# A change to a kernel

A Trainium2 kernel in raw Bass. Each change is traced through the code before it is run; then its result is given, and at the end why.

## The inputs

The reference program's inputs, by name, type and shape:

~~~text
x: float32 [32, 128, 128]
cond_1024: float32 [32, 128]
fside_Bx1x1024x16_0: float32 [32, 1, 128, 16]
itok_B_14_1018: int32 [32]
L0_cond_W_f: float32 [128, 128]
L0_cond_b_f: float32 [128]
L0_cond_W_i: float32 [128, 128]
L0_cond_b_i: float32 [128]
L0_cond_W_h: float32 [128, 128]
L0_cond_b_h: float32 [128]
L1_cond_W_router: float32 [8, 256]
L1_cond_router_bias: float32 [8]
L1_cond_s_w1: float32 [2, 256, 128]
L1_cond_s_w3: float32 [2, 256, 128]
L1_cond_s_w2: float32 [2, 128, 256]
L1_cond_r_w1: float32 [8, 128, 128]
L1_cond_r_w2: float32 [8, 128, 128]
L2_cond_W: float32 [128, 128]
L2_cond_fc_bias: float32 [128]
~~~

## The kernel

This version passes the check below. Parts that the changes do not touch are left out, as marked.

~~~python
import concourse.bass as bass
from concourse import mybir
from contextlib import ExitStack
B, S, D = 32, 128, 128
R = 16
E = 8
SHARED = 2
GB = 4
N = GB * S
GROUPS = B // GB
PAD = S + 1
EPS = 1e-8
KEEP = 0.8
BIG = 3.0e38
TINY = 1.2e-38
SU = SHARED * 2
# ... lines 17 to 23 stand in the diff
W1, W3, WR = 0, SU, 2 * SU
UPS = 2 * SU + E
X_CHUNKS = ((0, 1), (1, 2), (2, 3), (3, GROUPS))
TILE = 32
COND, BIASES, ROUTER = 0, B, B + 4
# ... lines 29 to 36 stand in the diff
    F32, F32R, I32 = mybir.dt.float32, mybir.dt.float32r, mybir.dt.int32
    ALU, ACT, AX = mybir.AluOpType, mybir.ActivationFunctionType, mybir.AxisListType
    gate_dram = nc.dram_tensor("gate_dram", [GROUPS, TILE, N], F32, kind="Internal").ap()
    with ExitStack() as ctx:
        def sb(name, shape, dt=F32):
            return ctx.enter_context(nc.sbuf_tensor(name, shape, dt))
        def sem(name):
            return ctx.enter_context(nc.semaphore(name))
        w_gate = sb("w_gate", [128, 3, 128])
        w_raw = sb("w_raw", [128, UPS, 128])
        w_hi = sb("w_hi", [128, UPS, 128], F32R)
# ... lines 48 to 51 left out
        x_hi = sb("x_hi", [128, N], F32R)
        x_lo = sb("x_lo", [128, N], F32R)
        down_hi = sb("down_hi", [128, NM, 128], F32R)
        down_lo = sb("down_lo", [128, NM, 128], F32R)
        lin_and_margin = sb("lin_and_margin", [128, 2 * S + E * E])
        w_lin = lin_and_margin[:, 0:2 * S]
        margin = lin_and_margin[:, 2 * S:].rearrange("p (e f) -> p e f", e=E)
        small = sb("small", [128, SMALL])
        router = small[:, ROUTER:ROUTER + 2 * TILE].rearrange("p (h e) -> p h e", h=2)
        cond = small[:, COND:COND + B]
        biases = small[:, BIASES:BIASES + 4]
        route_bias = small[:, ROUTE_BIAS:ROUTE_BIAS + E]
        index = small[:, INDEX:INDEX + 2]
        eps_col = sb("eps_col", [128, 1])
        ones = sb("ones", [128, 128])
        scan_mask = sb("scan_mask", [128, GB * PAD])
        tok_i = sb("tok_i", [128, B], I32)
        tok_f = sb("tok_f", [128, B])
        keep = sb("keep", [128, B])
        all_zero = sb("all_zero", [128, B])
        hit_a = sb("hit_a", [128, B])
        hit_b = sb("hit_b", [128, B])
# ... lines 74 to 79 stand in the diff
        gate_sum = sb("gate_sum", [128, N])
        log_sum = inv_sum = gate_sum
        forget_norm = sb("forget_norm", [128, N])
        inp_cand = sb("inp_cand", [128, N])
        new_info = sb("new_info", [128, N])
        rate = sb("rate", [128, GB * PAD])
        carry = sb("carry", [128, GB * PAD])
        pad_one = sb("pad_one", [128, GB * PAD])
        suffix = sb("suffix", [128, GB * PAD])
        decay = sb("decay", [128, GB * PAD])
        x_decay = sb("x_decay", [128, N])
# ... lines 91 to 105 stand in the diff
        silu = [sb(f"silu{p}", [128, N]) for p in range(2)]
        h_shared = sb("h_shared", [128, SU, N])
        h_gated = [sb(f"h_gated{p}", [128, N]) for p in range(NH)]
        gated_hi = [sb(f"gated_hi{p}", [128, N], F32R) for p in range(NM)]
        gated_lo = [sb(f"gated_lo{p}", [128, N], F32R) for p in range(NM)]
        x2 = sb("x2", [128, N])
        v_in = [sb(f"v_in{p}", [GB * R, 128]) for p in range(2)]
        u_in = [sb(f"u_in{p}", [GB * R, N]) for p in range(2)]
        w_eff = [sb(f"w_eff{p}", [128, N]) for p in range(2)]
        x3 = sb("x3", [128, N])
        scaling, retained = x2, x3
        x2_gain = hidden
        out_sb = sb("out_sb", [128, N])
        two_banks = ctx.enter_context(nc.psum_tensor("two_banks", [128, 2, N], F32))
        bank = [two_banks[:, 0, :]] + [ctx.enter_context(nc.psum_tensor(f"bank{i}", [128, N], F32)) for i in range(1, 7)]
        ACC, ROUTE, LINEAR = bank[5], bank[6], two_banks[:, 1, :]
        ROWS, PAIR = 2 * R, 2 * S
        PAIRS = ((bank[1], bank[2]), (bank[3], bank[4]), (bank[0], bank[1]), (bank[2], bank[3]))
        GATE_BANKS = (bank[4], bank[0], bank[1])
        FIRST_GATES = ((bank[4], bank[0], bank[3]), (bank[1], bank[2], ACC))
        EARLY_GATES = ((bank[3], bank[4], ACC), (bank[0], LINEAR, ROUTE))
        FIRST_ROUTE = bank[0]
        def gate_banks(g):
            return EARLY_GATES[g - 1] if g < 3 else GATE_BANKS
# ... lines 130 to 136 stand in the diff
        LAST = (LINEAR, bank[6], bank[0], bank[1])
        wg_loaded, small_loaded, consts_loaded = sem("wg_loaded"), sem("small_loaded"), sem("consts_loaded")
        tok_loaded = sem("tok_loaded")
        s1_loaded, s3_loaded, r1_loaded = sem("s1_loaded"), sem("s3_loaded"), sem("r1_loaded")
        down_loaded = sem("down_loaded")
        x_loaded = [sem(f"x{c}_loaded") for c in range(len(X_CHUNKS))]
        v_loaded = [sem(f"v_loaded{p}") for p in range(2)]
        u_loaded = [sem(f"u_loaded{p}") for p in range(2)]
        gate_stored = sem("gate_stored")
        gates_loaded = [[sem(f"gates_loaded{p}{q}") for q in range(E // 2)] for p in range(2)]
        out_stored = sem("out_stored")
        pool_ready, pads_ready, padding_ready = sem("pool_ready"), sem("pads_ready"), sem("padding_ready")
        keep_ready = sem("keep_ready")
        setup_step, cond_routed, route_cond_ready = sem("setup_step"), sem("cond_routed"), sem("route_cond_ready")
# ... lines 151 to 162 left out
        route_mm, score_rows_ready, score_ready = sem("route_mm"), sem("score_rows_ready"), sem("score_ready")
        gate_step, gates_T_ready = sem("gate_step"), sem("gates_T_ready")
        shared_mm, silu_ready, h_shared_ready = sem("shared_mm"), sem("silu_ready"), sem("h_shared_ready")
        expert_mm, gelu_ready, h_gated_ready, down_mm = sem("expert_mm"), sem("gelu_ready"), sem("h_gated_ready"), sem("down_mm")
        first_lo_ready = sem("first_lo_ready")
        down_split, gated_hi_ready, gated_lo_ready = sem("down_split"), sem("gated_hi_ready"), sem("gated_lo_ready")
        x2_ready = sem("x2_ready")
        lowrank_mm, w_eff_ready, linear_mm = sem("lowrank_mm"), sem("w_eff_ready"), sem("linear_mm")
        act2_ready, x3_ready, out_ready = sem("act2_ready"), sem("x3_ready"), sem("out_ready")
        last_x2_ready, last_linear_mm, last_act2_ready = sem("last_x2_ready"), sem("last_linear_mm"), sem("last_act2_ready")
        x2_gain_ready, last_out_ready = sem("x2_gain_ready"), sem("last_out_ready")
        half_gates, half_forget, half_inp, half_cand = sem("half_gates"), sem("half_forget"), sem("half_inp"), sem("half_cand")
        half_sum, half_log, half_inv, half_norm = sem("half_sum"), sem("half_log"), sem("half_inv"), sem("half_norm")
        half_new, half_ret, half_cum = sem("half_new"), sem("half_ret"), sem("half_cum")
# ... lines 177 to 182 stand in the diff
            return slice(h * 2 * PAD, (h + 1) * 2 * PAD)
        def pair_of(t, h):
            return t[:].rearrange("p (b s) -> p b s", b=GB)[:, 2 * h:2 * h + 2]
        def part(h, first, second):
            return (first, second)[h]
        def cols(g):
            return slice(g * N, (g + 1) * N)
        def seq(t):
            return t[:].rearrange("p (b s) -> p b s", b=GB)
        def backwards(t):
            return t[:, ::-1]
        @block.sync
        def _(sp):
            def load_x(c):
                a, b = X_CHUNKS[c]
                sp.dma_start(x_all[:, a * N:b * N], xT[:, a * N:b * N]).then_inc(x_loaded[c], 16)
# ... lines 199 to 203 left out
            def spread_gates(g):
# ... lines 205 to 209 left out
                for q in range(E // 2):
                    pair = gate_dram[g, 2 * q:2 * q + 2].rearrange("e t -> (e t)")
                    sp.dma_start(gates[g % 2][:, 2 * q * N:2 * (q + 1) * N],
# ... lines 213 to 231 left out
            for g in range(2, GROUPS):
                store(g - 2)
                if g + 1 < GROUPS:
                    load_lowrank(g + 1)
                spread_gates(g)
            store(GROUPS - 2)
            for h in range(2):
                sp.wait_ge(last_out_ready, h + 1)
                start = (GROUPS - 1) * N + h * HALF
                sp.dma_start(outT[:, start:start + HALF], x3[:, h * HALF:(h + 1) * HALF]).then_inc(out_stored, 16)
            sp.wait_ge(out_stored, 16 * (GROUPS + 1))
        @block.scalar
        def _(act):
            def load_table(name):
                nc.scalar.preload_act_table_set(name)
            def first_sigmoids(h):
                act.wait_ge(part(h, half_gates, gates_mm), 1)
                nc.scalar.activation(forget[0][:, side(h)], FIRST_GATES[h][0][:, 0:HALF], ACT.Sigmoid, bias=biases[:, 0:1])\
                    .then_inc(part(h, half_forget, forget_ready), 1)
                act.wait_ge(part(h, half_gates, gates_mm), 2)
                nc.scalar.activation(inp[:, side(h)], FIRST_GATES[h][1][:, 0:HALF], ACT.Sigmoid, bias=biases[:, 1:2])\
                    .then_inc(part(h, half_inp, inp_ready), 1)
            def sigmoids(g):
# ... lines 255 to 257 left out
                nc.scalar.activation(forget[g % 2][:], gate_banks(g)[0][:], ACT.Sigmoid, bias=biases[:, 0:1])\
# ... lines 259 to 262 left out
                nc.scalar.activation(inp_of(g)[:], gate_banks(g)[1][:], ACT.Sigmoid, bias=biases[:, 1:2]).then_inc(inp_ready, 1)
            def first_logs(h):
                act.wait_ge(part(h, half_sum, gate_sum_ready), 1)
                nc.scalar.activation(log_sum[:, side(h)], gate_sum[:, side(h)], ACT.Ln, bias=eps_col[:, 0:1])\
                    .then_inc(part(h, half_log, log_sum_ready), 1)
            def first_inverses(h):
                act.wait_ge(part(h, half_log, log_sum_ready), 1)
                nc.scalar.activation(inv_sum[:, side(h)], log_sum[:, side(h)], ACT.Exp, scale=-1.0)\
                    .then_inc(part(h, half_inv, inv_sum_ready), 1)
            def inverses(g):
                act.wait_ge(gate_sum_ready, g + 1)
                nc.scalar.activation(log_sum[:], gate_sum[:], ACT.Ln, bias=eps_col[:, 0:1]).then_inc(log_sum_ready, 1)
                act.wait_ge(log_sum_ready, g + 1)
                nc.scalar.activation(inv_sum[:], log_sum[:], ACT.Exp, scale=-1.0).then_inc(inv_sum_ready, 1)
            def first_retentions(h):
                act.wait_ge(part(h, half_norm, forget_norm_ready), 1)
                nc.scalar.activation(pair_of(log_ret, h)[:, :, 1:PAD], pair_of(forget_norm, h), ACT.Ln, bias=eps_col[:, 0:1])\
                    .then_inc(part(h, half_ret, log_ret_ready), 1)
            def first_scalings(h):
                act.wait_ge(part(h, half_cum, log_cum_ready), 1)
                for j in range(2 * h, 2 * h + 2):
                    last = nc.scalar.activation(scaling[:, j * S:(j + 1) * S], log_cum[:, j * PAD:j * PAD + S], ACT.Exp,
                                                scale=-1.0, bias=log_cum[:, j * PAD + S:(j + 1) * PAD])
                last.then_inc(part(h, half_scaling, scaling_ready), 1)
                nc.scalar.activation(pair_of(retained, h), pair_of(log_cum, h)[:, :, 1:PAD], ACT.Exp)\
                    .then_inc(part(h, half_retained, retained_ready), 1)
# ... lines 289 to 299 stand in the diff
            def silus(g):
                for s in range(SU):
                    k = SU * g + s
                    act.wait_ge(shared_mm, k + 1)
                    if k >= 2:
                        act.wait_ge(h_shared_ready, k - 1)
                    nc.scalar.activation(silu[s % 2][:], PAIRS[s][0][:], ACT.Silu).then_inc(silu_ready, 1)
                    if s == 1 and g >= 2:
                        output(g - 2)
                    if s == 1 and g == 0:
# ... lines 310 to 316 left out
            def x_high(g):
                act.wait_ge(x_loaded[len(X_CHUNKS) - 1], 16)
                if g > APART:
                    act.wait_ge(gates_mm, 3 * g)
                nc.scalar.activation(x_hi[:], x_all[:, cols(g)], ACT.Copy).then_inc(x_hi_ready, 1)
            def gated_high(g, i):
                k = E * g + MIDDLE[i]
# ... lines 324 to 327 left out
            def linear(g):
# ... lines 329 to 331 left out
                for j in range(GB):
                    last = nc.scalar.activation(LINEAR[:, j * S:(j + 1) * S], LINEAR[:, j * S:(j + 1) * S], ACT.Gelu,
                                                bias=bias2[:, GB * g + j:GB * g + j + 1])
                last.then_inc(act2_ready, 1)
            def output(g):
# ... lines 337 to 341 left out
                for j in range(GB):
                    last = nc.scalar.activation(out_sb[:, j * S:(j + 1) * S], x3[:, j * S:(j + 1) * S], ACT.Copy,
                                                scale=gain[:, GB * g + j:GB * g + j + 1])
                last.then_inc(out_ready, 1)
            load_table("sigmoid_and_others")
# ... lines 347 to 353 left out
            load_table("natural_log_exp_and_others")
            first_logs(0)
            first_logs(1)
            first_inverses(0)
            first_inverses(1)
            first_retentions(0)
            first_retentions(1)
            first_scalings(0)
            first_scalings(1)
            load_table("sigmoid_and_others")
            sigmoids(1)
            sigmoids(2)
            scores(0)
# ... lines 367 to 373 stand in the diff
                if g == 0:
                    load_table("natural_log_exp_and_others")
                    inverses(1)
                if 1 <= g < GROUPS - 2:
                    load_table("sigmoid_and_others")
                    sigmoids(g + 2)
                load_table("gelu_and_others")
                if g >= 1 and APART <= g + 3 < GROUPS:
                    x_high(g + 3)
                for e in range(E):
# ... lines 384 to 386 left out
                    if e - 1 in MIDDLE and g >= 1:
                        gated_high(g, MIDDLE.index(e - 1))
                    if e == 5 and g == 0:
                        act.wait_ge(down_loaded, 32)
                        nc.scalar.activation(down_hi[:], w_down[:, SU + MIDDLE[0]:SU + MIDDLE[0] + NM], ACT.Copy)\
                            .then_inc(down_split, 1)
                    if e == 6 and g == 0 and APART == 3:
                        x_high(3)
                    if e == 7 and g == 0:
                        nc.scalar.activation(w_gate_hi[:], w_gate[:], ACT.Copy).then_inc(gate_weight_split, 1)
                    if e == 2 and g >= 1 and nxt:
                        split_x1(g + 1)
                    if e == 4 and g == 0:
                        act.wait_ge(s1_loaded, 16)
                        act.wait_ge(s3_loaded, 16)
                        nc.scalar.activation(w_hi[:, W1:WR, :], w_raw[:, W1:WR, :], ACT.Copy).then_inc(shared_split, 1)
# ... lines 403 to 409 stand in the diff
                act.wait_ge(last_linear_mm, j + 1)
                column = GB * (GROUPS - 1) + j
                nc.scalar.activation(LAST[j][:, 0:S], LAST[j][:, 0:S], ACT.Gelu, bias=bias2[:, column:column + 1])\
                    .then_inc(last_act2_ready, 1)
        @block.gpsimd
        def _(pool):
            nc.gpsimd.memset(ones[:], 1.0).then_inc(pool_ready, 1)
            nc.gpsimd.memset(gate_cols[:], 0.0).then_inc(padding_ready, 1)
            def new_infos(g):
                pool.wait_ge(inv_sum_ready, g + 1)
                pool.wait_ge(inp_cand_ready, g + 1)
# ... lines 421 to 427 stand in the diff
                pool.wait_ge(new_info_ready, g + 1)
                pool.wait_ge(scaled_cum_ready, g)
                nc.gpsimd.tensor_tensor(seq(scaled)[:, :, 1:PAD], seq(suffix)[:, :, 1:PAD], seq(new_info), ALU.mult)\
                    .then_inc(scaled_ready, 1)
            def add_x(g):
                pool.wait_ge(decay_ready, g)
                if g >= 2:
                    pool.wait_ge(x1_ready, g)
                    pool.wait_ge(scaled_cum_ready, g + 1)
                nc.gpsimd.tensor_tensor(seq(x_decay), seq(decay)[:, :, 1:PAD], seq(x_all[:, cols(g)]), ALU.add)\
                    .then_inc(x_decay_ready, 1)
            def split_x1(g):
                pool.wait_ge(x1_hi_ready, g + 1)
                nc.gpsimd.tensor_tensor(x1_lo[g % 2][:], x1[g % 2][:], x1_hi[g % 2][:].bitcast(F32), ALU.subtract)\
                    .then_inc(x1_lo_ready, 1)
            def gate_total(g):
# ... lines 444 to 447 left out
                nc.gpsimd.tensor_tensor(gate_sum[:], forget[g % 2][:], inp_of(g)[:], ALU.add).then_inc(gate_sum_ready, 1)
            def first_low(g):
                k = E * g + MIDDLE[0]
# ... lines 451 to 453 left out
                nc.gpsimd.tensor_tensor(gated_lo[0][:], h_gated[k % NH][:], gated_hi[0][:].bitcast(F32), ALU.subtract)\
# ... lines 455 to 457 left out
            for g in range(GROUPS - 1):
                new_infos(g + 1)
                scale(g + 1)
                add_x(g + 1)
                if g + 2 < GROUPS:
# ... lines 463 to 466 left out
            first_low(GROUPS - 1)
        @block.vector
        def _(dve):
            tt = nc.vector.tensor_tensor
            def normalize(g):
                dve.wait_ge(inv_sum_ready, g + 1)
                tt(forget_norm[:], forget[g % 2][:], inv_sum[:], ALU.mult).then_inc(forget_norm_ready, 1)
                dve.wait_ge(forget_norm_ready, g + 1)
                nc.vector.tensor_scalar(seq(rate)[:, :, 1:PAD], seq(forget_norm), EPS, None, ALU.add).then_inc(rate_ready, 1)
            def suffix_product(g):
                dve.wait_ge(rate_ready, g)
                dve.wait_ge(scaled_ready, g)
                nc.vector.tensor_tensor_scan(backwards(suffix), backwards(rate), backwards(pad_one), 1.0, ALU.mult, ALU.add)\
                    .then_inc(suffix_ready, 1)
            def decay_product(g):
                nc.vector.tensor_copy(seq(carry)[:, :, 0:1], cond[:, GB * g:GB * (g + 1)].unsqueeze(2)).then_inc(carry_ready, 1)
                dve.wait_ge(carry_ready, g)
                dve.wait_ge(x_decay_ready, g - 1)
                nc.vector.tensor_tensor_scan(decay[:], rate[:], carry[:], 0.0, ALU.mult, ALU.add).then_inc(decay_ready, 1)
            def first_total(h):
                dve.wait_ge(part(h, half_forget, forget_ready), 1)
                dve.wait_ge(part(h, half_inp, inp_ready), 1)
                tt(gate_sum[:, side(h)], forget[0][:, side(h)], inp[:, side(h)], ALU.add)\
                    .then_inc(part(h, half_sum, gate_sum_ready), 1)
            def first_candidates(h):
                dve.wait_ge(part(h, half_gates, gates_mm), 3)
                nc.vector.scalar_tensor_tensor(inp_cand[:, side(h)], FIRST_GATES[h][2][:, 0:HALF], biases[:, 2:3],
                                               inp[:, side(h)], ALU.add, ALU.mult)\
                    .then_inc(part(h, half_cand, inp_cand_ready), 1)
            def first_normalize(h):
                dve.wait_ge(part(h, half_inv, inv_sum_ready), 1)
                tt(forget_norm[:, side(h)], forget[0][:, side(h)], inv_sum[:, side(h)], ALU.mult)\
                    .then_inc(part(h, half_norm, forget_norm_ready), 1)
            def first_news(h):
                dve.wait_ge(part(h, half_cand, inp_cand_ready), 1)
                tt(new_info[:, side(h)], inp_cand[:, side(h)], inv_sum[:, side(h)], ALU.mult)\
                    .then_inc(part(h, half_new, new_info_ready), 1)
            def first_retention(h):
                dve.wait_ge(part(h, half_ret, log_ret_ready), 1)
                nc.vector.tensor_tensor_scan(log_cum[:, padded(h)], scan_mask[:, padded(h)], log_ret[:, padded(h)], 0.0,
                                             ALU.mult, ALU.add).then_inc(part(h, half_cum, log_cum_ready), 1)
            def first_scale(h):
                dve.wait_ge(part(h, half_scaling, scaling_ready), 1)
                dve.wait_ge(part(h, half_new, new_info_ready), 1)
                tt(pair_of(scaled, h)[:, :, 1:PAD], pair_of(scaling, h), pair_of(new_info, h), ALU.mult)\
                    .then_inc(part(h, half_scaled, scaled_ready), 1)
            def first_scaled_sum(h):
                dve.wait_ge(part(h, half_scaled, scaled_ready), 1)
                nc.vector.tensor_tensor_scan(scaled_cum[:, padded(h)], scan_mask[:, padded(h)], scaled[:, padded(h)], 0.0,
                                             ALU.mult, ALU.add).then_inc(part(h, half_scaled_cum, scaled_cum_ready), 1)
            def first_hidden_state(h):
                dve.wait_ge(part(h, half_scaled_cum, scaled_cum_ready), 1)
                dve.wait_ge(part(h, half_retained, retained_ready), 1)
                for j in range(2 * h, 2 * h + 2):
                    last = nc.vector.scalar_tensor_tensor(
                        hidden[:, j * S:(j + 1) * S], retained[:, j * S:(j + 1) * S], cond[:, j:j + 1],
                        scaled_cum[:, j * PAD + 1:(j + 1) * PAD], ALU.mult, ALU.add)
                last.then_inc(part(h, half_hidden, hidden_ready), 1)
            def first_residual1(h):
                dve.wait_ge(part(h, half_hidden, hidden_ready), 1)
                tt(x1[0][:, side(h)], hidden[:, side(h)], x_all[:, side(h)], ALU.add).then_inc(part(h, half_x1, x1_ready), 1)
            def scaled_sum(g):
                dve.wait_ge(scaled_ready, g + 1)
                nc.vector.tensor_tensor_scan(scaled_cum[:], scan_mask[:], scaled[:], 0.0, ALU.mult, ALU.add)\
                    .then_inc(scaled_cum_ready, 1)
            def residual1(g):
                dve.wait_ge(scaled_cum_ready, g + 1)
                dve.wait_ge(x_decay_ready, g)
                tt(seq(x1[g % 2]), seq(scaled_cum)[:, :, 1:PAD], seq(x_decay), ALU.add).then_inc(x1_ready, 1)
            def candidates(g):
# ... lines 537 to 542 left out
                nc.vector.scalar_tensor_tensor(cand_of(g)[:], gate_banks(g)[2][:], biases[:, 2:3], inp_of(g)[:],
                                               ALU.add, ALU.mult)\
                    .then_inc(inp_cand_ready, 1)
            def turn_scores(g):
                dve.wait_ge(score_rows_ready, g + 1)
                if g >= 1:
                    dve.wait_ge(gates_T_ready, g)
                nc.vector.transpose(score[:], score_rows[:]).then_inc(score_ready, 1)
            sc = score[:].rearrange("p (k c) -> p k c", c=TILE)[:, :, 0:E]
            gate_out = gate_cols[:].rearrange("p (k c) -> p k c", c=TILE)[:, :, 0:E]
            def wide(t):
                return t[:].unsqueeze(2).to_broadcast([128, GB, E])
            def per_expert(t):
                return t.unsqueeze(1).to_broadcast([128, GB, E])
            def gate_link(g, done):
                def link(ins, wait=True):
                    nonlocal done
# ... lines 560 to 598 stand in the diff
            def shared(g, s):
                k = SU * g + s
                dve.wait_ge(silu_ready, k + 1)
                nc.vector.scalar_tensor_tensor(h_shared[:, s, :], silu[s % 2][:], 1.0 / SHARED, PAIRS[s][1][:],
                                               ALU.mult, ALU.mult).then_inc(h_shared_ready, 1)
            def expert(g, e):
                k = E * g + e
                dve.wait_ge(gelu_ready, k + 1)
                if e % 2 == 0:
                    dve.wait_ge(gates_loaded[g % 2][e // 2], 16 * (g // 2 + 1))
                if k >= NH:
                    dve.wait_ge(down_mm, k - NH + 1)
                tt(h_gated[k % NH][:], UP[e][:], gates[g % 2][:, e * N:(e + 1) * N], ALU.mult).then_inc(h_gated_ready, 1)
            def x_low(g):
                if g == APART:
                    dve.wait_ge(gate_weight_split, 1)
                    tt(w_gate_lo[:], w_gate[:], w_gate_hi[:].bitcast(F32), ALU.subtract).then_inc(gate_weight_split, 1)
                dve.wait_ge(x_hi_ready, g - APART + 1)
                if g > APART:
                    dve.wait_ge(gates_mm, 3 * g)
                tt(x_lo[:], x_all[:, cols(g)], x_hi[:].bitcast(F32), ALU.subtract).then_inc(x_lo_ready, 1)
            def gated_low(g, i):
                k = E * g + MIDDLE[i]
                dve.wait_ge(gated_hi_ready, NM * (g - 1) + i + 1)
                if g >= 2:
                    dve.wait_ge(down_mm, k - E + 1)
                tt(gated_lo[i][:], h_gated[k % NH][:], gated_hi[i][:].bitcast(F32), ALU.subtract).then_inc(gated_lo_ready, 1)
            def residual2(g):
                dve.wait_ge(down_mm, E * (g + 1))
                if g >= 1:
                    dve.wait_ge(linear_mm, g)
                nc.vector.scalar_tensor_tensor(x2[:], ACC[:], 1.0 / 4, x1[g % 2][:], ALU.mult, ALU.add)\
                    .then_inc(x2_ready, 1)
            def effective(g):
                dve.wait_ge(lowrank_mm, 2 * g + 2)
                if g == 0:
                    dve.wait_ge(consts_loaded, 16)
                if g >= 2:
                    dve.wait_ge(linear_mm, g - 1)
                nc.vector.scalar_tensor_tensor(w_eff[g % 2][:].rearrange("p (h c) -> p h c", h=2), two_banks[:, :, 0:PAIR],
                                               1.0 / (D * R), w_lin[:].unsqueeze(1).to_broadcast([128, 2, PAIR]),
                                               ALU.mult, ALU.add).then_inc(w_eff_ready, 1)
            def residual3(g):
# ... lines 642 to 645 left out
                tt(x3[:], LINEAR[:], x2[:], ALU.add).then_inc(x3_ready, 1)
            setup = [0]
            def link(ins):
                setup[0] += 1
                ins.then_inc(setup_step, 1)
                dve.wait_ge(setup_step, setup[0])
# ... lines 652 to 654 left out
            link(nc.vector.memset(scan_mask[:], 1.0))
# ... lines 656 to 663 left out
            nc.vector.tensor_scalar(keep[:], cond, KEEP, None, ALU.is_lt).then_inc(keep_ready, 1)
            link(nc.vector.tensor_scalar(bias2[:], cond, biases[:, 3:4], None, ALU.add))
            assert setup[0] == BIAS_STEP, setup
            dve.wait_ge(tok_loaded, 16)
            link(nc.vector.tensor_copy(tok_f[:], tok_i[:]))
            nc.vector.tensor_scalar(hit_a[:], tok_f[:], index[:, 0:1], None, ALU.is_equal)
            link(nc.vector.tensor_scalar(hit_b[:], tok_f[:], index[:, 1:2], None, ALU.is_equal))
            link(tt(hit_a[:], hit_a[:], hit_b[:], ALU.add))
            first_total(0)
            first_total(1)
            first_candidates(0)
            first_candidates(1)
# ... lines 676 to 681 stand in the diff
            first_news(0)
            first_retention(0)
            first_news(1)
            first_retention(1)
            first_scale(0)
            first_scaled_sum(0)
            first_scale(1)
            first_hidden_state(0)
            first_residual1(0)
            first_scaled_sum(1)
            first_hidden_state(1)
            first_residual1(1)
            candidates(1)
            def first_x1_low():
                dve.wait_ge(x1_hi_ready, 1)
                tt(x1_lo[0][:], x1[0][:], x1_hi[0][:].bitcast(F32), ALU.subtract).then_inc(x1_lo_ready, 1)
            def shared_low(first, past):
                dve.wait_ge(shared_split, 1)
                pairs = [t[:, W1:WR, :].rearrange("p (h s) c -> p h s c", h=2)[:, :, first:past, :]
                         for t in (w_lo, w_raw, w_hi)]
                tt(pairs[0], pairs[1], pairs[2].bitcast(F32), ALU.subtract).then_inc(shared_split, 1)
            def routed_low():
                dve.wait_ge(routed_split, 1)
                tt(w_lo[:, WR:UPS, :], w_raw[:, WR:UPS, :], w_hi[:, WR:UPS, :].bitcast(F32), ALU.subtract)\
                    .then_inc(routed_split, 1)
            def down_low():
                dve.wait_ge(down_split, 1)
                tt(down_lo[:], w_down[:, SU + MIDDLE[0]:SU + MIDDLE[0] + NM], down_hi[:].bitcast(F32), ALU.subtract)\
                    .then_inc(down_split, 1)
            def mask_gain():
                link(tt(hit_b[:], all_zero[:], hit_a[:], ALU.mult))
                link(tt(gain[:], hit_b[:], keep[:], ALU.max))
                nc.vector.tensor_scalar(gain[:], gain[:], 1.0, None, ALU.add).then_inc(keep_ready, 1)
                dve.wait_ge(keep_ready, 2)
                assert setup[0] == SETUP_STEPS, setup
            def first_step():
                turn_scores(0)
                compare(0)
# ... lines 720 to 733 left out
                expert(0, 1)
                decay_product(1)
                expert(0, 2)
                expert(0, 3)
                scaled_sum(1)
                expert(0, 4)
                residual1(1)
                expert(0, 5)
                expert(0, 6)
                expert(0, 7)
                shared_low(0, 1)
# ... lines 745 to 764 stand in the diff
                if nxt:
                    suffix_product(g + 1)
                shared(g, 3)
            def experts(g):
                nxt = g + 1 < GROUPS
                if g + 2 < GROUPS:
                    candidates(g + 2)
                if nxt:
                    decay_product(g + 1)
                    scaled_sum(g + 1)
                expert(g, 0)
                expert(g, 1)
                if nxt:
                    residual1(g + 1)
                expert(g, 2)
                expert(g, 3)
                if g == 1:
                    down_low()
                residual3(g - 1)
                expert(g, 4)
                expert(g, 5)
                gated_low(g, 1)
                expert(g, 6)
                gated_low(g, 2)
# ... lines 789 to 794 stand in the diff
            for g in range(1, GROUPS):
                start(g)
                experts(g)
            last = GROUPS - 1
            dve.wait_ge(down_mm, E * GROUPS)
            dve.wait_ge(linear_mm, last)
            for h in range(2):
                half = slice(h * HALF, (h + 1) * HALF)
                nc.vector.scalar_tensor_tensor(x2[:, half], ACC[:, half], 1.0 / 4, x1[last % 2][:, half], ALU.mult, ALU.add)\
                    .then_inc(last_x2_ready, 1)
            for j in range(GB):
                dve.wait_ge(last_x2_ready, j // 2 + 1)
                nc.vector.tensor_scalar(x2_gain[:, j * S:(j + 1) * S], x2[:, j * S:(j + 1) * S],
                                        gain[:, GB * last + j:GB * last + j + 1], None, ALU.mult).then_inc(x2_gain_ready, 1)
            dve.wait_ge(out_ready, last)
            for j in range(GB):
                dve.wait_ge(last_act2_ready, j + 1)
                dve.wait_ge(x2_gain_ready, j + 1)
                done = nc.vector.scalar_tensor_tensor(x3[:, j * S:(j + 1) * S], LAST[j][:, 0:S],
                                                      gain[:, GB * last + j:GB * last + j + 1],
                                                      x2_gain[:, j * S:(j + 1) * S], ALU.mult, ALU.add)
                if j % 2:
                    done.then_inc(last_out_ready, 1)
        @block.tensor
        def _(pe):
            def split_product(out, w, g):
                hi, lo = x1_hi[g % 2][:], x1_lo[g % 2][:]
                nc.tensor.matmul(out, w_hi[:, w, :], hi, start=True, stop=False)
                nc.tensor.matmul(out, w_lo[:, w, :], hi, start=False, stop=False)
                return nc.tensor.matmul(out, w_hi[:, w, :], lo, start=False, stop=True)
            def keep_clock(n, out=ROUTE):
                for _ in range(n):
                    nc.tensor.matmul(out[:, 0:128], ones[:], ones[:], start=True, stop=True)
            def gate_waits(g, n):
# ... lines 829 to 835 stand in the diff
                    pe.wait_ge(silu_ready, SU * (g - 2) + 3)
                else:
                    pe.wait_ge(h_shared_ready, SU * (g - 2) + 3)
            def first_gates(h, n):
                nc.tensor.matmul(FIRST_GATES[h][n][:, 0:HALF], w_gate[:, n, :], x_all[:, side(h)], start=True, stop=True)\
                    .then_inc(part(h, half_gates, gates_mm), 1)
            def gates_pre(g):
                starts = [a for a, _ in X_CHUNKS]
                if g in starts:
                    pe.wait_ge(x_loaded[starts.index(g)], 16)
                for n in (WF, WI, WH):
                    gate_waits(g, n)
                    if g < APART:
                        last = nc.tensor.matmul(gate_banks(g)[n][:], w_gate[:, n, :], x_all[:, cols(g)], start=True, stop=True)
                    else:
                        if n == WF:
                            pe.wait_ge(gate_weight_split, 2)
                            pe.wait_ge(x_lo_ready, g - APART + 1)
# ... lines 854 to 889 left out
            def first_shared(s):
                pe.wait_ge(*((score_rows_ready, 1) if s == 2 else (h_shared_ready, 1)))
                whole_product(PAIRS[s][0][:], W1 + s, slice(0, N))
                pe.wait_ge(silu_ready, s - 1)
                whole_product(PAIRS[s][1][:], W3 + s, slice(0, N)).then_inc(shared_mm, 1)
            def shared_up(g, s):
# ... lines 896 to 903 left out
                elif s == 2:
                    pe.wait_ge(w_eff_ready, g + 1)
# ... lines 906 to 925 left out
            def route(g):
                pe.wait_ge(x1_ready, g + 1)
                if g >= 1:
                    pe.wait_ge(score_rows_ready, g)
# ... lines 930 to 932 left out
                for j in range(GB):
                    last = nc.tensor.matmul(route_bank(g)[j * TILE:(j + 1) * TILE, 0:S], router[:, 0, :], x1[g % 2][:, j * S:(j + 1) * S],
                                            start=True, stop=True, tile_position=(0, j * TILE))
                last.then_inc(route_mm, 1)
            def up(g, e):
                if g == 0 and e == 0:
                    pe.wait_ge(routed_split, 2)
                    pe.wait_ge(x1_lo_ready, 1)
                no_gates = g == 0 or g + 2 >= GROUPS
                if e == 0:
                    pe.wait_ge(silu_ready, SU * g + 4)
                elif e == 1:
                    pe.wait_ge(h_shared_ready, SU * g + 4)
                elif e == 2:
                    pe.wait_ge(*((h_shared_ready, SU * g + 2) if no_gates else (forget_ready, g + 3)))
                elif e == 3:
                    pe.wait_ge(*((silu_ready, SU * g + 3) if no_gates else (inp_ready, g + 3)))
                elif e == 4:
                    pe.wait_ge(*((h_shared_ready, SU * g + 3) if no_gates else (inp_cand_ready, g + 3)))
                else:
                    pe.wait_ge(h_gated_ready, E * g + e - 4)
                split_product(UP[e][:], WR + e, g).then_inc(expert_mm, 1)
            def expert_down(g, e):
                k = E * g + e
                if g >= 1 and e in MIDDLE:
                    i = MIDDLE.index(e)
# ... lines 959 to 972 left out
            def linear(g):
                pe.wait_ge(x2_ready, g + 1)
                pe.wait_ge(w_eff_ready, g + 1)
                if g >= 1:
                    pe.wait_ge(x3_ready, g)
                for j in range(GB):
                    last = nc.tensor.matmul(LINEAR[:, j * S:(j + 1) * S], w_eff[g % 2][:, j * S:(j + 1) * S],
                                            x2[:, j * S:(j + 1) * S], start=True, stop=True)
                last.then_inc(linear_mm, 1)
            def step(g):
                nxt = g + 1 < GROUPS
# ... lines 984 to 992 left out
                shared_down(g, 1)
                if 1 <= g < GROUPS - 2:
                    gates_pre(g + 2)
                shared_down(g, 2)
                shared_down(g, 3)
                for e in range(5):
                    up(g, e)
                for e in range(E):
                    if e == 5 and g == 0:
                        route(1)
# ... lines 1003 to 1016 stand in the diff
            pe.wait_ge(wg_loaded, 16)
            pe.wait_ge(x_loaded[0], 16)
            first_gates(0, WF)
            first_gates(0, WI)
            first_gates(1, WF)
            first_gates(1, WI)
            first_gates(0, WH)
            first_gates(1, WH)
            pe.wait_ge(keep_ready, 1)
            nc.tensor.matmul(ROUTE[:, KEPT:KEPT + B], ones[:], keep[:], start=True, stop=True)
            for j in range(GB):
                last = nc.tensor.matmul(ROUTE[j * TILE:(j + 1) * TILE, KEPT + B:KEPT + B + GROUPS], router[:, 1, :],
# ... lines 1029 to 1041 left out
            for g in range(GROUPS):
                step(g)
            pe.wait_ge(x3_ready, GROUPS - 1)
            keep_clock(1)
            last = GROUPS - 1
            for j in range(GB):
                pe.wait_ge(last_x2_ready, j // 2 + 1)
                nc.tensor.matmul(LAST[j][:, 0:S], w_eff[last % 2][:, j * S:(j + 1) * S], x2[:, j * S:(j + 1) * S],
                                 start=True, stop=True).then_inc(last_linear_mm, 1)
_OUT = (D, B * S)
def kernel(x, cond_1024, fside_Bx1x1024x16_0, itok_B_14_1018, L0_cond_W_f, L0_cond_b_f, L0_cond_W_i, L0_cond_b_i,
# ... lines 1053 to 1064 left out
    sides = lay(fside[:, 0].reshape(GROUPS, GB, D, R), 1, 3, 0, 2)
    diagonal = np.zeros((GB, R, GROUPS, GB, D), f)
# ... lines 1067 to 1071 left out
    margin = np.where(e[None] < e[:, None], 0.0, np.where(e[None] > e[:, None], TINY, BIG)).astype(f)
    arrays = {
        "xT": lay(np.asarray(x).reshape(B * S, D), 1, 0),
# ... lines 1075 to 1080 left out
        "vT": sides.reshape(GB * R, GROUPS * D),
        "uD": diagonal.reshape(GB * R, GROUPS * N),
# ... lines 1083 to 1089 left out
        "wlT": np.concatenate([lay(L2_cond_W, 1, 0)] * 2 + [np.broadcast_to(margin.reshape(-1), (128, E * E))], 1),
# ... lines 1091 to 1098 left out
    return np.ascontiguousarray(np.asarray(outT).reshape(D, B, S).transpose(1, 2, 0))
~~~

## The check

Each version is built for the chip and then run in the instruction-level simulator with its race detector on. The run must end, and the outputs must be finite and agree with the reference within bounds. A version can fail by a data race, a semaphore race, a deadlock, NaN or inf, wrong values, a read of memory that it has not written, or a refusal by the build. The simulator fills memory that was never written with NaN and refuses most reads of bytes that still belong to an earlier tile.

## Change 1, to the kernel above

~~~diff
--- before.py
+++ after.py
@@ -17,7 +17,7 @@
 NH = 6
 HALF = N // 2
 KEPT = 128
-MIDDLE = (2, 3, 4, 5, 6)
+MIDDLE = (1, 2, 3, 4, 5, 6)
 NM = len(MIDDLE)
 APART = 3
 WF, WI, WH = 0, 1, 2
@@ -29,8 +29,9 @@
 ROUTE_BIAS = ROUTER + 2 * TILE
 INDEX = ROUTE_BIAS + E
 SMALL = INDEX + 2
-GATE_STEPS = 13
-KEPT_STEP = 6
+FIRST_STEPS = 12
+GATE_STEPS = 14
+KEPT_STEP = 7
 SETUP_STEPS = 8
 BIAS_STEP = 2
 def build(nc, xT, small_in, vT, uD, itok, gatesT, s1T, s3T, s2T, r1T, r2T, wlT, outT):
@@ -74,6 +75,7 @@
         gain = sb("gain", [128, B])
         bias2 = sb("bias2", [128, B])
         route_cond = sb("route_cond", [128, GROUPS])
+        minus_cond = sb("minus_cond", [128, GROUPS])
         x_all = sb("x_all", [128, B * S])
         forget = [sb(f"forget{p}", [128, N]) for p in range(2)]
         inp = sb("inp", [128, N])
@@ -91,15 +93,16 @@
         log_ret, log_cum = suffix, decay
         scaled = sb("scaled", [128, GB * PAD])
         scaled_cum = sb("scaled_cum", [128, GB * PAD])
-        hidden = sb("hidden", [128, N])
+        hidden = x_decay
         x1 = [sb(f"x1_{p}", [128, N]) for p in range(2)]
         x1_hi = [sb(f"x1_hi{p}", [128, N], F32R) for p in range(2)]
         x1_lo = [sb(f"x1_lo{p}", [128, N], F32R) for p in range(2)]
         score_rows = sb("score_rows", [128, S])
         score = sb("score", [128, S])
-        t8 = {n: sb(n, [128, GB, E]) for n in ("biased", "above", "chosen", "kept", "even", "gate_a")}
+        t8 = {n: sb(n, [128, GB, E]) for n in ("risen", "sigma", "biased", "above", "kept", "even", "gate_a")}
         t1 = {n: sb(n, [128, GB]) for n in ("denom", "empty2", "divisor", "inv_denom")}
-        pairs = {n: sb(n, [128, GB, E, E]) for n in ("lead", "beaten")}
+        lead = sb("lead", [128, GB, E, E])
+        beaten = lead
         gate_cols = sb("gate_cols", [128, S])
         gate_T = sb("gate_T", [128, S])
         gates = [sb(f"gates{p}", [128, E * N]) for p in range(2)]
@@ -130,7 +133,7 @@
         def inp_of(g):
             return out_sb if g == 2 else inp
         def cand_of(g):
-            return hidden if g == 2 else inp_cand
+            return x3 if g == 2 else inp_cand
         def route_bank(g):
             return ROUTE if g else FIRST_ROUTE
         UP = (bank[2], bank[3], bank[4], bank[0], bank[1], bank[2], bank[3], bank[4])
@@ -177,6 +180,8 @@
         half_scaling, half_retained, half_scaled = sem("half_scaling"), sem("half_retained"), sem("half_scaled")
         half_scaled_cum, half_hidden, half_x1 = sem("half_scaled_cum"), sem("half_hidden"), sem("half_x1")
         block = ctx.enter_context(nc.Block())
+        def steps_behind(g):
+            return FIRST_STEPS + GATE_STEPS * (g - 1) if g else 0
         def side(h):
             return slice(h * HALF, (h + 1) * HALF)
         def padded(h):
@@ -289,11 +294,15 @@
             def scores(g):
                 act.wait_ge(route_mm, g + 1)
                 if g == 0:
-                    act.wait_ge(route_cond_ready, 1)
+                    act.wait_ge(route_cond_ready, 2)
                 else:
                     act.wait_ge(score_ready, g)
-                nc.scalar.activation(score_rows[:], route_bank(g)[:, 0:S], ACT.Sigmoid, bias=route_cond[:, g:g + 1])\
-                    .then_inc(score_rows_ready, 1)
+                if g == 0:
+                    nc.scalar.activation(score_rows[:], FIRST_ROUTE[:, 0:S], ACT.Sigmoid, bias=route_cond[:, 0:1])\
+                        .then_inc(score_rows_ready, 1)
+                else:
+                    nc.scalar.activation(score_rows[:], ROUTE[:, 0:S], ACT.Exp, scale=-1.0, bias=minus_cond[:, g:g + 1])\
+                        .then_inc(score_rows_ready, 1)
             def split_x1(g):
                 act.wait_ge(x1_ready, g + 1)
                 nc.scalar.activation(x1_hi[g % 2][:], x1[g % 2][:], ACT.Copy).then_inc(x1_hi_ready, 1)
@@ -367,7 +376,6 @@
             for g in range(GROUPS):
                 nxt = g + 1 < GROUPS
                 if g >= 1 and nxt:
-                    load_table("natural_log_exp_and_others")
                     inverses(g + 1)
                 load_table("silu_and_others")
                 silus(g)
@@ -403,7 +411,7 @@
                 if g == 0:
                     split_x1(1)
                 if nxt:
-                    load_table("sigmoid_and_others")
+                    load_table("natural_log_exp_and_others")
                     scores(g + 1)
             output(GROUPS - 2)
             for j in range(GB):
@@ -421,7 +429,7 @@
                 if g == 1:
                     pool.wait_ge(rate_ready, 1)
                 else:
-                    pool.wait_ge(gate_step, GATE_STEPS * (g - 1) + KEPT_STEP)
+                    pool.wait_ge(gate_step, steps_behind(g - 1) + KEPT_STEP)
                 nc.gpsimd.tensor_tensor(new_info[:], cand_of(g)[:], inv_sum[:], ALU.mult).then_inc(new_info_ready, 1)
             def scale(g):
                 pool.wait_ge(suffix_ready, g)
@@ -560,39 +568,47 @@
                     ins.then_inc(gate_step, 1)
                     done += 1
                     if wait:
-                        dve.wait_ge(gate_step, GATE_STEPS * g + done)
+                        dve.wait_ge(gate_step, steps_behind(g) + done)
                 return link
-            def compare(g):
+            def score_of(g):
+                return t8["sigma"][:] if g else sc
+            def sigmas(g):
                 link = gate_link(g, 0)
                 dve.wait_ge(score_ready, g + 1)
+                link(nc.vector.tensor_scalar(t8["risen"][:], sc, 1.0, None, ALU.add))
+                link(nc.vector.reciprocal(t8["sigma"][:], t8["risen"][:]))
+            def compare(g):
+                if g:
+                    sigmas(g)
+                link = gate_link(g, 2 if g else 0)
                 if g == 0:
+                    dve.wait_ge(score_ready, 1)
                     dve.wait_ge(consts_loaded, 16)
-                link(tt(t8["biased"][:], sc, per_expert(route_bias), ALU.add))
+                link(tt(t8["biased"][:], score_of(g), per_expert(route_bias), ALU.add))
                 others = t8["biased"][:].unsqueeze(2).to_broadcast([128, GB, E, E])
                 own = t8["biased"][:].unsqueeze(3).to_broadcast([128, GB, E, E])
-                link(tt(pairs["lead"][:], others, own, ALU.subtract))
-                link(tt(pairs["beaten"][:], pairs["lead"][:], margin.unsqueeze(1).to_broadcast([128, GB, E, E]), ALU.is_ge))
+                link(tt(lead[:], others, own, ALU.subtract))
+                link(tt(beaten[:], lead[:], margin.unsqueeze(1).to_broadcast([128, GB, E, E]), ALU.is_ge))
             def count(g):
-                link = gate_link(g, 3)
-                link(nc.vector.tensor_reduce(t8["above"][:], pairs["beaten"][:], AX.X, ALU.add))
-                link(nc.vector.tensor_scalar(t8["chosen"][:], t8["above"][:], 2.0, None, ALU.is_lt))
-                link(tt(t8["kept"][:], t8["chosen"][:], sc, ALU.mult))
+                link = gate_link(g, 5 if g else 3)
+                link(nc.vector.tensor_reduce(t8["above"][:], beaten[:], AX.X, ALU.add))
+                link(nc.vector.scalar_tensor_tensor(t8["kept"][:], t8["above"][:], 2.0, score_of(g), ALU.is_lt, ALU.mult))
             def divisors(g):
-                link = gate_link(g, 6)
+                link = gate_link(g, 7 if g else 5)
                 link(nc.vector.tensor_reduce(t1["denom"][:], t8["kept"][:], AX.X, ALU.add))
                 link(nc.vector.tensor_scalar(t1["empty2"][:], t1["denom"][:], 1e-9, 2.0, ALU.is_le, ALU.mult))
                 link(nc.vector.scalar_tensor_tensor(t1["divisor"][:], t1["denom"][:], 1e-9, t1["empty2"][:], ALU.add, ALU.add),
                      wait=False)
-                link(tt(t8["even"][:], t8["chosen"][:], wide(t1["empty2"]), ALU.mult))
+                link(nc.vector.scalar_tensor_tensor(t8["even"][:], t8["above"][:], 2.0, wide(t1["empty2"]), ALU.is_lt, ALU.mult))
             def chosen_gates(g):
-                link = gate_link(g, 10)
+                link = gate_link(g, 11 if g else 9)
                 if g == 0:
                     dve.wait_ge(padding_ready, 1)
                 link(nc.vector.reciprocal(t1["inv_denom"][:], t1["divisor"][:]), wait=False)
                 link(nc.vector.scalar_tensor_tensor(t8["gate_a"][:], t8["even"][:], 0.5, t8["kept"][:], ALU.mult, ALU.add))
                 link(tt(gate_out, t8["gate_a"][:], wide(t1["inv_denom"]), ALU.mult), wait=False)
             def gates_out(g):
-                dve.wait_ge(gate_step, GATE_STEPS * (g + 1))
+                dve.wait_ge(gate_step, steps_behind(g + 1))
                 if g >= 1:
                     dve.wait_ge(gate_stored, 16 * g)
                 nc.vector.transpose(gate_T[:], gate_cols[:]).then_inc(gates_T_ready, 1)
@@ -676,6 +692,8 @@
             dve.wait_ge(cond_routed, 1)
             link(nc.vector.tensor_scalar(all_zero[:], ROUTE[:, KEPT:KEPT + B], 0.0, None, ALU.is_equal))
             nc.vector.tensor_copy(route_cond[:], ROUTE[:, KEPT + B:KEPT + B + GROUPS]).then_inc(route_cond_ready, 1)
+            nc.vector.tensor_scalar(minus_cond[:], ROUTE[:, KEPT + B:KEPT + B + GROUPS], -1.0, None, ALU.mult)\
+                .then_inc(route_cond_ready, 1)
             effective(0)
             first_normalize(0)
             first_normalize(1)
@@ -745,20 +763,18 @@
                 shared_low(1, SU)
             def start(g):
                 nxt = g + 1 < GROUPS
-                if APART < g + 2 < GROUPS:
-                    x_low(g + 2)
                 turn_scores(g)
                 compare(g)
+                residual2(g - 1)
                 effective(g)
                 count(g)
-                residual2(g - 1)
                 shared(g, 0)
                 divisors(g)
                 shared(g, 1)
                 chosen_gates(g)
                 gates_out(g)
-                if g + 2 == APART:
-                    x_low(APART)
+                if APART <= g + 2 < GROUPS:
+                    x_low(g + 2)
                 if nxt:
                     normalize(g + 1)
                 shared(g, 2)
@@ -789,6 +805,7 @@
                 gated_low(g, 3)
                 expert(g, 7)
                 gated_low(g, 4)
+                gated_low(g, 5)
                 if g == 1:
                     mask_gain()
             first_step()
@@ -829,7 +846,7 @@
                 if g == 1:
                     pe.wait_ge((half_cand, half_forget, inp_cand_ready)[n], 1)
                 elif g == 2:
-                    pe.wait_ge((w_eff_ready, w_eff_ready, route_cond_ready)[n], 1)
+                    pe.wait_ge((w_eff_ready, w_eff_ready, route_cond_ready)[n], n // 2 + 1)
                 elif n == 0:
                     pe.wait_ge(h_shared_ready, SU * (g - 2) + 2)
                 elif n == 1:
@@ -1003,14 +1020,15 @@
                     if e == 6 and g == 0:
                         lowrank(1)
                         shared_up(1, 0)
-                    if e == 2 and g >= 1:
+                    if e == 1 and g >= 1:
+                        up(g, 6)
                         up(g, 7)
                         if nxt:
                             lowrank(g + 1)
                             shared_up(g + 1, 0)
                             route(g + 1)
                     expert_down(g, e)
-                    if e + 5 < (E if g == 0 else E - 1):
+                    if e + 5 < (E if g == 0 else E - 2):
                         up(g, e + 5)
             pe.wait_ge(pool_ready, 1)
             keep_clock(10)
~~~

### Trace

1. The hunks, in order.
   - `MIDDLE` gains expert 1, so NM is 6.
   - The step constants become 12, 14 and 7.
   - `minus_cond` is new.
   - `hidden` becomes `x_decay`. `t8` loses `chosen` and gains `risen` and `sigma`. `beaten` becomes `lead`.
   - `cand_of(2)` moves to x3, and `steps_behind` is new.
   - `scores` uses Exp for g≥1 and waits for `route_cond_ready` 2 at g=0.
   - The activation table loads move.
   - The Pool wait and the DVE gate chain are renumbered.
   - Another ROUTE reader is added.
   - `start` is reordered: `residual2` comes earlier and `x_low` later.
   - `gated_low(g, 5)` is added.
   - The PE wait for ROUTE becomes `n // 2 + 1`.
   - up(6), up(7), lowrank, shared_up and route move before down 1.

2. Does NM=6 fit SBUF? Growth per partition is 2·2048 for hi/lo, 1024 for down_hi/down_lo, 32 for minus_cond and 128 for t8. Savings are 2048 (hidden) and 1024 (beaten), so the net is +2208. Printed tensors, with w_lo 8192, w_down 6144 and w_gate_hi/lo 3072 inferred for the omitted declarations, sum to about 211772 bytes. The Trainium skill's SBUF page leaves about 208 KiB = 212992 usable. The margin is about 1.2 KB, and rounding the tensors to 32 bytes takes about 0.2 KB. It fits, on an inferred sum.

3. Are the gate counts right?
   - g=0: compare 3, count 2 (5), divisors 4 (9), chosen_gates 3 (12). This equals FIRST_STEPS, and the offsets 3, 5, 9 match.
   - g≥1: sigmas 2, compare to 5, count to 7, divisors to 11, chosen_gates to 14. The offsets 2, 5, 7, 11 match.
   - Pool `new_infos(2)` waits for 12+7=19, which is `kept` of group 1. For g=7 it waits for 12+14·5+7=89, which is `kept` of group 6.
   - `gates_out(7)` waits for 12+98=110, the final total.

4. Are same-engine reads covered in the chain? `even` reads `above` (waited for in count) and `empty2`, whose link waits. `divisor` does not wait, but the wait after `even` includes it before the reciprocal. The wait after `gate_a` covers `inv_denom` before `gate_out`. `risen` and `sigma` both wait, and `score_ready` precedes `risen`. The in-place `beaten` reads and writes the same element of a fully completed `lead`, with identical access patterns. All are closed.

5. Is the arithmetic equal? Exp(-r - c) followed by 1/(1+e) is the sigmoid. `(above < 2) * score` is the old chosen·score, and `(above < 2) * empty2` is the old even. `minus_cond` takes all eight columns from the same PSUM slice times -1. Exp rounding differs slightly from Sigmoid, so a flipped top-2 would need a near tie. Values agree.

6. Who orders `minus_cond` and the ROUTE bank? DVE increments `route_cond_ready` to 1, then to 2. ACT `scores(0)` waits for 2 before any `scores(1)` read. The PE gates of group 2 write bank0, LINEAR and ROUTE. The ROUTE wait is `2 // 2 + 1 = 2`, and the other two are w_eff_ready ≥ 1, as before. The tensor-queue lines 1029 to 1041 are left out; the printed writer is ordered.

7. Tables. At the end of trip 0, `natural_log_exp_and_others` is loaded, then `scores(1)` runs Exp. Trip 1 starts with `inverses(2)`, Ln and Exp, in the same set. The Trainium skill says that set holds both. Trip 7 has no inverses and loads silu. `scores(0)` still follows the sigmoid load.

8. Does `hidden = x_decay` collide? `add_x(1)` is the first Pool write and waits for `decay_ready` 1. That comes from `decay_product(1)` after `expert(0, 1)` on DVE, whose gelu depends on x1 and so on `first_residual1`. Later Pool writes wait for x1_ready. At the tail `x2_gain` is written on DVE after `residual1(7)`, the last reader, which had waited for x_decay_ready 7. Closed.

9. Does x3 as candidate collide? It is `retained` first, read by `first_hidden_state` before the old `hidden` readers finish. The call to `candidates(2)` is not printed, but it formerly had to follow those later readers. The Pool read in `new_infos(2)` leads to `scaled_ready` 3, and `scaled_sum(2)` in `experts(1)` waits for it. `residual3(0)` overwrites x3 only after `expert(1, 3)`. Ordered.

10. Does moving `residual2(g-1)` ahead of count make a cycle? It needs down_mm 8g. Downs of g-1 need experts, hi and lo of g-1. For g=2, the Pool wait for 19 is in loop trip 1, while down_mm 16 needs `first_low(1)`. If that were in a later trip there would be a cycle at `new_infos(3)`. The call sits in lines 463 to 466, and the printed tail `first_low(GROUPS - 1)` fits trip g doing `first_low(g)`. In trip 1 the Pool wait for 19 is not met in `start(2)` but in `start(1)`, where residual2(0) needs down_mm 8 and group 0 has no lo parts. In trip 2 the wait for 33 needs down_mm 16, hence `first_low(1)` from trip 1. No cycle.

11. Does the PE reorder deadlock at g≥1? Order: ups 0..4, down 0, up 5, up 6 (h_gated_ready 8g+2), up 7 (8g+3), lowrank, shared_up(g+1, 0), route, down 1. DVE expert 5 needs down_mm 8g, expert 6 needs 8g+1 (down 0, issued), and expert 7 needs 8g+2 (down 1). shared_up(g+1, 0) writes bank1 and bank2, last used by experts 4 and 5, so nothing there needs expert 7. lowrank needs bank0 (expert 3) and LINEAR (`residual3(g-1)`, before expert 4). route needs x1_ready g+2, given after expert 1. ups 5, 6, 7 reuse the banks of experts 0, 1, 2, matching their waits. The hidden waits of shared_up cannot be counted, but the bank use requires nothing later.

12. Middle parts. Pool handles index 0 (expert 1), and DVE indices 1 to 5 are all called, each after its expert. ACT gives hi of expert e-1 at e=2..7. Expert 7 replaces the slot of 8g+1 only after down 1. At g=1, `down_low` runs after expert 3 and needs no down 1. The lo counts waited for in lines 959 to 972 are not printed.

13. `x_low(g+2)` now follows gates_out. PE `gates_pre(g+2)` waits for x_lo after `shared_down(g, 1)`, and DVE reaches x_low with only `shared(g, 1)` behind it. The WH bank needs `shared(g, 2)`, which follows x_low without needing gates. ACT `x_high(g+3)` waits for gates_mm 3(g+3), thus after x_lo was read. No cycle.

14. Forecast: no printed line fails. The riskiest new access is the early shared_up before down 1, closed by its banks belonging to experts 4 and 5, whose completion needs no down 1. Residual risk lies in omitted counts and the narrow SBUF margin. A pass is expected.

Verdict before the run: it passes the check (chance of passing: 82 in 100).

### Result

The version failed with a data race.

~~~text
PsumBankConflict: PSUM bank conflict (core 0): PE WRITE(two_banks) and the earlier DVE READ(two_banks) both use PSUM bank 1, partitions 0-31, and nothing orders them: the earlier instruction is DVE instruction #86 and engine PE is only synchronized with DVE instructions through #85.
Prior Instruction I-1131 : DVE TensorScalarPtr wait:S[lowrank_mm]>=4 out=[dt.float32@w_eff1_set:[[512, 128], [1, 512]]] in=[dt.float32@two_banks_set:[[1024, 128], [512, 2], [1, 256]], 0.00048828125, dt.float32@lin_and_margin_set:[[320, 128], [0, 2], [1, 256]]] op0=AluOpType.mult reverse0=False op1=AluOpType.add reverse1=False apply_transpose=False is_tensor_scalar_addr=False is_scalar_tensor_tensor=True is_tensor_tensor_scan=False negate_second_output=False  update:S[w_eff_ready]++1
Current Instruction I-2096 :  PE Matmult wait:S[w_eff_ready]>=1 out=[dt.float32@two_banks_set+512:[[1024, 128], [1, 128]]] in=[dt.float32@x2_set:[[512, 128], [1, 128]], dt.float32@w_eff0_set:[[512, 128], [1, 128]]] start_tensor_calc=True stop_tensor_calc=True tile_size=(128, 128) tile_position=(0, 0) 
~~~

## Trying a fix

The earlier access is `effective(1)` on DVE (#86): it waits for `lowrank_mm` 4, writes `w_eff1` and reads the first 256 columns of both halves of `two_banks`. The later one is PE's `linear(0)`, writing LINEAR, the second half, at offset 512 after `w_eff_ready` 1. Formerly `residual2(g-1)` followed `effective(g)`, so `x2_ready` g also covered that read. The change puts `residual2(g-1)` first; `x2_ready` 1 then reaches only #85, and `w_eff_ready` 1 is `effective(0)`. A repair must hold `linear(g)` until `effective(g+1)` has finished: `w_eff_ready` g+2. Waiting on PE keeps the early `residual2`. The other half, bank 0, already has `w_eff_ready` g+1 before `shared_up` at `s == 2`; the tail follows the last `effective`. The same slip shows at no other printed place.

~~~diff
--- before.py
+++ after.py
@@ -990,5 +990,5 @@
             def linear(g):
                 pe.wait_ge(x2_ready, g + 1)
-                pe.wait_ge(w_eff_ready, g + 1)
+                pe.wait_ge(w_eff_ready, g + 2)
                 if g >= 1:
                     pe.wait_ge(x3_ready, g)
~~~

`w_eff_ready` g+2 is the increment of the conflicting read, so PE becomes ordered behind it. `effective(g+1)` needs `lowrank(g+1)`, issued earlier, and `linear_mm` g, so no cycle arises. `effective(g+2)` waits for `linear_mm` g+1, so its increment follows the wait. The final `linear_mm` wait of 7 suggests that `linear` stops at group 6, where the count is 8, all that DVE gives. Left-out waits and later groups may still hide a second fault. Chance of passing: 84 in 100.

The patched version passed the check.

The pass confirms that awaiting `w_eff_ready` g+2 in PE `linear(g)` closes the reported conflict without deadlock; the patched version was not run on a chip. It cures the fault and keeps `residual2` early, giving up only the unsafe overlap of `linear(g)` with `effective(g+1)`. Running `effective(g)` before `residual2(g - 1)` would also do. "issued earlier" and the stop at group 6 rested partly on left-out calls; the run bears them out.

## Why change 1 failed

A wait protects a bank only if the awaited increment comes after the last read of it. Before the change, `start` put `effective(g)` ahead of `residual2(g - 1)`, so the `x2_ready` wait did this for `LINEAR` without naming it.

A chip would be exposed too (not run). The Trainium skill's PSUM page says a TensorE write against a VectorE read in one bank and quadrant raises `PSUM_COLLISION`, with mostly wrong reads.

The trace in hindsight. Step 10 is right that there is no cycle, but it stopped short. It asked only "Does moving `residual2(g-1)` ahead of count make a cycle?" and counted `down_mm` waits. It missed that the call had also passed `effective(g)`. An order that cannot deadlock is not thereby safe; the step never asked what the increment of `x2_ready` had been protecting.

Step 11 considered `LINEAR` only as a target of lowrank, with `residual3(g-1)` as its earlier reader, and left out `effective` as a reader. Step 14's "no printed line fails" is false, and its "riskiest new access", the early `shared_up`, was the wrong place: the patched version keeps it and passes.

To carry over. When a change swaps two instructions on one engine, list who waits on the semaphore of the one moved earlier, and check whether that wait also protected a read or a write by the one now behind it, here a PSUM bank that PE then writes.
